# A change to a kernel

A Trainium2 kernel in Tile for eight cores. Each change is traced through the code before it is run; then its result is given, and at the end why.

## The inputs

From the reference program:

~~~python
kernel_name = 'mk_seq_preln_d1_jaxref_r2_2a0788'
~~~

The reference program's inputs, by name, type and shape, before any split over the cores:

~~~text
L0_attn_x: bfloat16 [4, 2048, 512]
L0_attn_Wq: bfloat16 [512, 1024]
L0_attn_Wk: bfloat16 [512, 1024]
L0_attn_Wv: bfloat16 [512, 1024]
L0_attn_Wo: bfloat16 [1024, 512]
L0_attn_Wa: bfloat16 [512, 16]
L0_attn_ba: bfloat16 [16]
L0_ffn_CB: bfloat16 [512, 512]
L0_ffn_SCB: bfloat16 [512]
L0_ffn_bias: bfloat16 [512]
~~~

## The kernel

This version passes the check below.

~~~python
from contextlib import ExitStack, nullcontext
import ml_dtypes
import numpy as np
from concourse import bass, mybir
from concourse.libnrt import PhysicalAddress, get_dma_mask_from_physical, logical_to_physical_core_id
BF = mybir.dt.bfloat16
F16 = mybir.dt.float16
F32 = mybir.dt.float32
AF = mybir.ActivationFunctionType
OP = mybir.AluOpType
ENG = mybir.EngineType
P = 128
D = 512
H = 16
NC = 8
BIG = 60000.0
PIECES = [(c, 0, D) for c in range(NC - 1)] + [(NC - 1, 0, 256), (NC - 1, 256, D)]
def input_shard_spec():
    return {"L0_attn_x": (("core_a", "core_b"), "hbm", None)}
def _peer(arm, r):
    lg = arm.logical - arm.logical % 8 + r
    ph = logical_to_physical_core_id(lg, arm.node_id_4, trn_type="TRN2")
    return ph, PhysicalAddress.from_phys(ph, node_id=arm.node_id_4)
def _popcount(m):
    return bin(m).count("1")
def _consts():
    t = np.arange(P)
    rh = np.zeros((96, H, P), np.float32)
    for b in range(H):
        rh[b, b, :] = -1
        rh[16 + b, b, :] = -1
    rh[32, :, :] = 1
    for m in range(1, 64):
        rh[32 + m, :, :] = ((t % 64) < m)[None, :]
    lh = np.zeros((64, 2, P), np.float32)
    lh[0, 0, 64:] = -BIG
    for m in range(1, 64):
        lh[m, 0, m] = -BIG
        lh[m, 1, 64 + m] = -BIG
    lh = np.repeat(lh[:, :, None, :], NC, axis=2)
    return rh.reshape(96, H * P).astype(np.float16), lh.reshape(64, 2 * NC * P).astype(np.float16)
def kernel(tc, ins, outs):
    nc = tc.nc
    x_d = ins["L0_attn_x"][0]
    out = outs[0].rearrange("b (h n) d -> (b h) n d", h=2)
    t_np = np.arange(P)
    every = nc.dram_tensor("gathered", [8, NC * P, D], BF)
    e_d = nc.dram_tensor("exp_l", [H, NC * P], BF)
    diag_d = nc.dram_tensor("diag_l", [NC, 2, H, H, P], F16)
    rh_n, lh_n = _consts()
    with ExitStack() as es:
        pool = lambda name, bufs=1, **k: es.enter_context(tc.sbuf_pool(name=name, bufs=bufs, **k))
        cst = pool("cst")
        keep = pool("keep")
        sm = pool("small", 4)
        work = pool("work", 2)
        ps = es.enter_context(tc.psum_pool(name="ps", bufs=1))
        mmt = lambda shape, dt=F32: ps.tile(shape, dt, name="mm", bufs=4)
        bigt = lambda: ps.tile([P, 2, 512], F32, name="big", bufs=2)
        nc.scalar.preload_act_table_set("natural_log_exp_and_others")
        xs = keep.tile([P, NC, D], BF, name="xs")
        xv = x_d.rearrange("(c p) d -> p c d", p=P)
        t8k = lambda shape: work.tile(shape, BF, name="t8k", bufs=5)
        t1k = lambda shape: work.tile(shape, BF, name="t1k", bufs=4)
        t4k = lambda shape, dt=BF: work.tile(shape, dt, name="t4k", bufs=9)
        wk = t8k([P, 4, 1024])
        wq = t8k([P, 4, 1024])
        wv = t8k([P, 4, 1024])
        cbf = t4k([P, 4, D])
        wview = {k: ins[k].rearrange("(o p) n -> p o n", p=P) for k in ("L0_attn_Wq", "L0_attn_Wk", "L0_attn_Wv", "L0_attn_Wo")}
        def wload(t, name, half):
            s = slice(half * 512, half * 512 + 512)
            nc.sync.dma_start(out=t[:, :, s], in_=wview[name][:, :, s])
        nc.sync.dma_start(out=xs[:, 0, :], in_=xv[:, 0, :])
        nc.sync.dma_start(out=xs[:, 1:3, :], in_=xv[:, 1:3, :])
        wload(wv, "L0_attn_Wv", 0)
        nc.sync.dma_start(out=xs[:, 3:5, :], in_=xv[:, 3:5, :])
        nc.sync.dma_start(out=xs[:, 5:8, :], in_=xv[:, 5:8, :])
        wload(wv, "L0_attn_Wv", 1)
        rh = [keep.tile([P, H, P], F16, name="rh%d" % k) for k in range(2)]
        for half in range(2):
            wload(wq, "L0_attn_Wq", half)
        for half in range(2):
            wload(wk, "L0_attn_Wk", half)
        scb = cst.tile([P, 4], BF, name="scb")
        nc.sync.dma_start(out=scb[:], in_=ins["L0_ffn_SCB"].rearrange("(o p) -> p o", p=P))
        nc.sync.dma_start(
            out=diag_d[:].rearrange("c k b e i -> (c k b) (e i)"),
            in_=nc.inline_tensor(np.zeros((1, H * P), np.float16), "c_zero")[0].partition_broadcast(2 * NC * H),
        )
        lh = keep.tile([P, 2, NC, P], F16, name="lh")
        nc.sync.dma_start(
            out=lh[64:128].rearrange("p a c j -> p (a c j)"), in_=nc.inline_tensor(lh_n, "c_lh")[:]
        )
        rh_c = nc.inline_tensor(rh_n, "c_rh")
        for k in range(2):
            nc.sync.dma_start(out=rh[k][32:128].rearrange("p h i -> p (h i)"), in_=rh_c[:])
        bias = cst.tile([P, D], BF, name="bias")
        nc.sync.dma_start(out=bias[:], in_=ins["L0_ffn_bias"][:].partition_broadcast(P))
        nc.sync.dma_start(out=cbf[:], in_=ins["L0_ffn_CB"].rearrange("(o p) k -> p o k", p=P))
        ident = cst.tile([P, P], BF, name="ident")
        nc.scalar.dma_start(out=ident[:], in_=nc.inline_tensor(np.eye(P, dtype=ml_dtypes.bfloat16), "c_ident")[:])
        wa = keep.tile([P, 4, H], BF, name="wa")
        nc.scalar.dma_start(out=wa[:], in_=ins["L0_attn_Wa"].rearrange("(o p) n -> p o n", p=P))
        ba2 = cst.tile([P, H], BF, name="ba2")
        nc.scalar.dma_start(out=ba2[:], in_=ins["L0_attn_ba"][:].partition_broadcast(P))
        tri = cst.tile([P, P], F16, name="tri")
        nc.scalar.dma_start(
            out=tri[:], in_=nc.inline_tensor((t_np[:, None] <= t_np[None, :]).astype(np.float16), "c_tri")[:]
        )
        ones = cst.tile([P, P], F16, name="ones")
        nc.gpsimd.memset(ones[:], 1.0)
        eps_ln = cst.tile([P, 1], F32, name="eps_ln")
        nc.gpsimd.memset(eps_ln[:], 1e-5)
        one_c = cst.tile([P, 1], F32, name="one_c")
        nc.gpsimd.memset(one_c[:], 1.0)
        gat = {
            gi: keep.tile([P, 7, b - a], BF, name="gat%d" % gi) for gi, (c, a, b) in enumerate(PIECES) if c >= NC - 3
        }
        sin = keep.tile([P, 8, 65], F32, name="sin")
        nc.gpsimd.memset(sin[:], 0.0)
        v1 = keep.tile([P, NC, H, 65], BF, name="v1")
        nc.gpsimd.memset(v1[:, :, :, 64:65], 1.0)
        sl = keep.tile([P, NC - 1, 8, 65], BF, name="sl")
        cc = es.enter_context(
            tc.collective(replica_groups=[list(range(8))], shared_outs=[sin[:], every[:]] + [g[:] for g in gat.values()], sems=1 + len(PIECES))
        )
        xnt = keep.tile([P, 4, NC * P], BF, name="xnt")
        ktok, kpair = {}, [None]
        kt = keep.tile([P, 8, NC * P], BF, name="kt")
        cbt = keep.tile([P, 4, D], BF, name="cbt")
        w_all = keep.tile([P, NC, H], F32, name="w_all")
        dpair = keep.tile([P, NC, 8], F32, name="dpair")
        ppair = keep.tile([P, NC, 8], F32, name="ppair")
        fin = xs
        es.enter_context(tc.manual_schedule(engines={ENG.PE}))
        def layernorm(src, dst, tag, st=None, after=None):
            if st is None:
                st = sm.tile([P, 6], F32, name="st_" + tag)
                with tc.issue_after(after.ins) if after else nullcontext():
                    nc.vector.bn_stats(st[:], src)
            mv = sm.tile([P, 2], F32, name="mv_" + tag)
            nc.vector.bn_aggr(mv[:], st[:])
            lv = sm.tile([P, 1], F32, name="lv_" + tag)
            nc.scalar.activation(lv[:], mv[:, 1:2], AF.Ln, bias=eps_ln[:])
            rs = sm.tile([P, 1], F32, name="rs_" + tag)
            nc.scalar.activation(rs[:], lv[:], AF.Exp, scale=-0.5)
            return nc.vector.tensor_scalar(dst, src, mv[:, 0:1], rs[:], OP.subtract, OP.mult)
        last_dve = [None]
        def elu1(dst, src):
            e = t1k([P, D])
            nc.scalar.activation(e[:], src, AF.Exp)
            nc.vector.tensor_scalar(e[:], e[:], 1.0, None, OP.min)
            last_dve[0] = nc.vector.scalar_tensor_tensor(dst, src, 1.0, e[:], OP.add, OP.max)
        junk = mmt([P, D])
        for _ in range(40):
            nc.tensor.matmul(junk[:, 0:P], ones[:], ones[:], start=True, stop=True)
        gate = bigt()[:].rearrange("p a n -> p (a n)")
        xn_t, norm = {}, {}
        def stage_ln(c):
            xn_t[c] = t1k([P, D])
            norm[c] = layernorm(xs[:, c, :], xn_t[c][:], "a", after=norm.get(c - 2))
        def stage_t(c):
            tp = mmt([P, 4, P], BF)
            for o in range(4):
                nc.tensor.transpose(tp[:, o, :], xn_t[c][:, o * P : o * P + P], ident[:])
            nc.scalar.copy(xnt[:, :, c * P : c * P + P], tp[:])
        def stage_gate(c):
            for o in range(4):
                nc.tensor.matmul(
                    gate[:, c * H : c * H + H], xnt[:, o, c * P : c * P + P], wa[:, o, :], start=o == 0, stop=o == 3
                )
        def project(w, c, half):
            p = mmt([P, D])
            for o in range(4):
                nc.tensor.matmul(
                    p[:], xnt[:, o, c * P : c * P + P], w[:, o, half * 512 : half * 512 + 512], start=o == 0, stop=o == 3
                )
            return p
        def stage_k(c, half):
            p = project(wk, c, half)
            if half == 0:
                if c % 2 == 0:
                    kpair[0] = t4k([P, 2, 1024])
                ktok[c] = kpair[0][:, c % 2]
            elu1(ktok[c][:, half * 512 : half * 512 + 512], p[:])
        def stage_kt(c):
            tp = mmt([P, 8, P], BF)
            for p in range(8):
                nc.tensor.transpose(tp[:, p, :], ktok[c][:, p * P : p * P + P], ident[:])
            nc.scalar.copy(kt[:, :, c * P : c * P + P], tp[:])
        lh2 = keep.tile([P, 2, NC, H], F16, name="lh2")
        def stage_la():
            ba2f = cst.tile([P, H], F32, name="ba2f")
            nc.vector.tensor_scalar(ba2f[:], ba2[:], 2.0, None, OP.add)
            zb = work.tile([P, NC, H], F32, name="zb", bufs=1)
            nc.vector.tensor_tensor(
                zb[:], gate[:, 0:128].rearrange("p (c h) -> p c h", h=H),
                ba2f[:].unsqueeze(1).to_broadcast([P, NC, H]), OP.add,
            )
            za = work.tile([P, NC, H], F32, name="za", bufs=1)
            nc.scalar.activation(za[:], zb[:], AF.Abs)
            nc.scalar.activation(za[:], za[:], AF.Exp, scale=-1.0)
            nc.scalar.activation(za[:], za[:], AF.Ln, bias=one_c[:])
            la = work.tile([P, NC, H], F32, name="la", bufs=1)
            nc.vector.scalar_tensor_tensor(la[:], zb[:], 0.0, za[:], OP.min, OP.subtract)
            nc.vector.tensor_scalar(la[:], la[:], -87.0, None, OP.max)
            nc.vector.tensor_copy(lh2[:, 0], la[:])
            nc.vector.tensor_tensor(lh2[:, 1], la[:], lh2[:, 0], OP.subtract)
        def stage_lmm():
            lt = bigt()
            for c in range(NC):
                for part in range(2):
                    nc.tensor.matmul(
                        lt[0:16, c // 4, (c % 4) * P : (c % 4) * P + P], lh2[:, part, c, :], tri[:],
                        start=part == 0, stop=part == 1,
                    )
            ltv = lt[0:16].rearrange("p a n -> p (a n)")
            nd = NC * P
            hl = t4k([H, 2, nd], F16)
            nc.vector.tensor_copy(hl[:, 0], ltv[:, 0:nd])
            nc.vector.tensor_tensor(hl[:, 1], ltv[:, 0:nd], hl[:, 0], OP.subtract)
            for part in range(2):
                nc.sync.dma_start(
                    out=bass.AP(
                        tensor=diag_d, offset=part * H * H * P,
                        ap=[[(H + 1) * P, H], [2 * H * H * P, NC], [1, P]],
                    ),
                    in_=hl[:, part].rearrange("p (c i) -> p c i", i=P),
                )
            for part in range(2):
                for a in range(2):
                    nc.sync.dma_start(
                        out=lh[32 + 16 * part : 48 + 16 * part, a],
                        in_=hl[:, part].rearrange("p (c i) -> p c i", i=P),
                    )
            for k, mat in ((1, tri), (2, ones)):
                for part in range(2):
                    nc.tensor.matmul(
                        gate[:, k * 128 : k * 128 + 128], mat[:], lh2[:, part], start=part == 0, stop=part == 1
                    )
            el = t4k([H, NC * P])
            nc.scalar.activation(el[:], ltv, AF.Exp)
            nc.sync.dma_start(out=e_d[:], in_=el[:])
            lsb = work.tile([P, NC, H], F32, name="zb", bufs=1)
            nc.vector.tensor_copy(lsb[:], gate[:, 128:256].rearrange("p (c h) -> p c h", h=H))
            tsb = work.tile([P, NC, H], F32, name="la", bufs=1)
            nc.vector.tensor_copy(tsb[:], gate[:, 256:384].rearrange("p (c h) -> p c h", h=H))
            nc.vector.tensor_tensor(w_all[:], tsb[:], lsb[:], OP.subtract)
            nc.scalar.activation(w_all[:], w_all[:], AF.Exp)
            cum = work.tile([P, NC, H], F32, name="za", bufs=1)
            nc.gpsimd.memset(cum[:, 0, :], 0.0)
            for c in range(1, NC):
                nc.gpsimd.tensor_tensor(cum[:, c, :], cum[:, c - 1, :], tsb[:, c - 1, :], OP.add)
            for dst, src in ((dpair, tsb), (ppair, cum)):
                for par in range(2):
                    rows = slice(par * 64, par * 64 + 64)
                    nc.scalar.activation(
                        dst[rows], src[rows].rearrange("p c (i r) -> p c i r", r=2)[:, :, :, par], AF.Exp
                    )
        qt, qe, em = {}, {}, {}
        def stage_em(t2):
            em[t2] = t8k([P, 8, 512])
            ev = e_d[:].rearrange("(i r) n -> r i n", r=2)
            for par in range(2):
                nc.sync.dma_start(
                    out=em[t2][par * 64 : par * 64 + 64], in_=ev[par, :, t2 * 512 : t2 * 512 + 512].partition_broadcast(64)
                )
            qe[t2] = em[t2]
        def stage_q(t2, p):
            if p == 0:
                qt[t2] = t8k([P, 8, 512])
            pp = mmt([P, D])
            for o in range(4):
                nc.tensor.matmul(
                    pp[:], wq[:, o, p * P : p * P + P], xnt[:, o, t2 * 512 : t2 * 512 + 512], start=o == 0, stop=o == 3
                )
            elu1(qt[t2][:, p, :], pp[:])
        def stage_qe(t2, p):
            eng = nc.gpsimd if p % 2 or t2 else nc.vector
            eng.tensor_tensor(qe[t2][:, p, :], qt[t2][:, p, :], em[t2][:, p, :], OP.mult)
        dsb, at = {}, {}
        def stage_rh(c):
            nc.sync.dma_start(
                out=rh[c % 2][0:32].rearrange("p h i -> p (h i)"), in_=diag_d[c].rearrange("k b e i -> (k b) (e i)")
            )
        def stage_d(c, g):
            if g == 0:
                dsb[c] = t4k([P, 2, 2, 4, P])
            for par in range(2):
                dp = mmt([P, 4, P])
                for a in range(2):
                    mv = rh[c % 2][:, g * 8 + par : g * 8 + 8 : 2, a * 64 : a * 64 + 64]
                    nc.tensor.matmul(dp[:, :, a * 64 : a * 64 + 64], lh[:, a, c, :], mv, start=True, stop=True)
                nc.scalar.activation(dsb[c][:, g, par], dp[:], AF.Exp)
            if g == 1 and c + 2 < NC:
                stage_rh(c + 2)
        def stage_sc(c, g):
            t2, tl, tg = c // 4, slice((c % 4) * P, (c % 4) * P + P), slice(c * P, c * P + P)
            sc = bigt()
            scv = sc[:].rearrange("p r (i n) -> p r i n", n=P)
            for i in range(4):
                p = g * 4 + i
                for par in range(2):
                    rows = slice(par * 64, par * 64 + 64)
                    nc.tensor.matmul(scv[:, par, i, :], kt[rows, p, tg], qt[t2][rows, p, tl], start=True, stop=True)
            a = at[c, g] = dsb[c][:, g]
            nc.vector.tensor_tensor(a, scv, a, OP.mult)
        vw = {}
        def stage_v(c, half):
            p = project(wv, c, half)
            nc.scalar.copy(v1[:, c, half * 8 : half * 8 + 8, 0:64], p[:].rearrange("p (h d) -> p h d", d=64))
        def stage_vw(c):
            vw[c] = work.tile([P, H, 65], BF, name="vw", bufs=2)
            nc.gpsimd.tensor_tensor(
                vw[c][:], v1[:, c, :, :], w_all[:, c, :].unsqueeze(2).to_broadcast([P, H, 65]), OP.mult
            )
        s32 = [None]
        def stage_u(c):
            u = bigt()
            for p in range(8):
                for par in range(2):
                    h = 2 * p + par
                    nc.tensor.matmul(
                        u[par * 64 : par * 64 + 64, p // 4, (p % 4) * 65 : (p % 4) * 65 + 65],
                        ktok[c][:, h * 64 : h * 64 + 64], vw[c][:, h, :], start=True, stop=True,
                    )
            uv = u[:, :, 0:260].rearrange("p a (i d) -> p a i d", d=65)
            s_new = work.tile([P, 8, 65], F32, name="s32")
            sv = s_new[:].rearrange("p (a i) d -> p a i d", a=2)
            if c == 0:
                nc.vector.tensor_copy(sv, uv)
            else:
                tmp = work.tile([P, 8, 65], F32, name="s_tmp", bufs=1)
                nc.gpsimd.tensor_tensor(
                    tmp[:], s32[0][:], dpair[:, c, :].unsqueeze(2).to_broadcast([P, 8, 65]), OP.mult
                )
                nc.vector.tensor_tensor(sv, uv, tmp[:].rearrange("p (a i) d -> p a i d", a=2), OP.add)
            s32[0] = s_new
            if c + 1 < NC:
                nc.scalar.copy(sl[:, c, :, :], s_new[:])
        def exchange():
            s_out = s32[0]
            for arm in tc.SwitchCoreId([ENG.Pool], n=256):
                r = arm.logical % 8
                if r % 2 == 0:
                    ph, pa = _peer(arm, r + 1)
                    cc.remote_dma(
                        sin[:], s_out[:], remote_sem=cc.sems[0], pid=pa.pnc, routing_id=pa.rid,
                        dma_engine_mask=get_dma_mask_from_physical(arm.pa.phys, ph),
                    )
                else:
                    cc.wait_entry_barrier(synchronizes=[sin[:]])
                    ph, _ = _peer(arm, r - 1)
                    cc.wait_inc(cc.sems[0], _popcount(get_dma_mask_from_physical(ph, arm.pa.phys)), acquire=[sin[:]])
        def scale_cb():
            with tc.issue_after(last_dve[0].ins):
                scf = cst.tile([P, 4], F32, name="scf")
                nc.vector.tensor_scalar(scf[:], scb[:], 1.0 / 127.0, None, OP.mult)
                for o in range(4):
                    nc.vector.tensor_scalar(cbf[:, o, :], cbf[:, o, :], scf[:, o : o + 1], None, OP.mult)
        def stage_cb(o):
            tp = mmt([P, 4, P], BF)
            for k in range(4):
                nc.tensor.transpose(tp[:, k, :], cbf[:, o, k * P : k * P + P], ident[:])
            nc.scalar.copy(cbt[:, :, o * P : o * P + P], tp[:])
        sx, on, ot, x1t, x1b, yn, ynt = {}, {}, {}, {}, {}, {}, {}
        def stage_sx(c):
            sx[c] = work.tile([P, 8, 65], BF, name="sx")
            if c == 0:
                nc.gpsimd.tensor_copy(sx[c][:], sin[:])
                return
            st = work.tile([P, 8, 65], F32, name="s_tmp", bufs=1)
            nc.gpsimd.tensor_tensor(st[:], sin[:], ppair[:, c, :].unsqueeze(2).to_broadcast([P, 8, 65]), OP.mult)
            nc.gpsimd.tensor_tensor(sx[c][:], st[:], sl[:, c - 1, :, :], OP.add)
        def new_on(c):
            both = t4k([P, 2, 1024])
            on[c], ot[c] = both[:, 0], both[:, 1].rearrange("p (k n) -> p k n", n=P)
        def stage_av(c, groups):
            t2, tl = c // 4, slice((c % 4) * P, (c % 4) * P + P)
            if 0 in groups:
                new_on(c)
            ovs = {g: bigt() for g in groups}
            for g in groups:
                for i in range(4):
                    p = g * 4 + i
                    for par in range(2):
                        rows = slice(par * 64, par * 64 + 64)
                        nc.tensor.matmul(
                            ovs[g][:, par, i * 65 : i * 65 + 65], qe[t2][rows, p, tl], sx[c][rows, p, :],
                            start=i == 0, stop=False, skip_group_check=True,
                        )
            for g in groups:
                ov = ovs[g]
                for i in range(4):
                    for par in range(2):
                        h = g * 8 + 2 * i + par
                        nc.tensor.matmul(
                            ov[:, par, i * 65 : i * 65 + 65], at[c, g][:, par, i, :], v1[:, c, h, :],
                            start=False, stop=i == 3, skip_group_check=True,
                        )
                o4 = ov[:, :, 0:260].rearrange("p r (i d) -> p r i d", d=65)
                den = sm.tile([P, 2, 4], F32, name="den")
                nc.vector.tensor_scalar(den[:], o4[:, :, :, 64], 1e-6, None, OP.add)
                nc.vector.reciprocal(den[:], den[:])
                nc.vector.tensor_tensor(
                    on[c][:, g * 512 : g * 512 + 512].rearrange("p (i r d) -> p r i d", r=2, d=64),
                    o4[:, :, :, 0:64], den[:].unsqueeze(3).to_broadcast([P, 2, 4, 64]), OP.mult,
                )
        def stage_ot(c):
            tp = mmt([P, 8, P], BF)
            for p in range(8):
                nc.tensor.transpose(tp[:, p, :], on[c][:, p * P : p * P + P], ident[:])
            nc.scalar.copy(ot[c], tp[:])
        wo = [None]
        def load_wo():
            wo[0] = t8k([P, 8, D])
            nc.sync.dma_start(out=wo[0][:], in_=wview["L0_attn_Wo"])
        def stage_wo(c, mid):
            x1 = work.tile([P, D], BF, name="x1")
            parts = [(0, D)] if c + 1 < NC else [(0, 256), (256, D)]
            st = sm.tile([P, len(parts), 6], F32, name="st_b%d" % len(parts))
            for k, (a, b) in enumerate(parts):
                yp = mmt([P, b - a])
                for p in range(8):
                    if p == 4 and k + 1 == len(parts):
                        mid()
                    nc.tensor.matmul(yp[:], ot[c][:, p, :], wo[0][:, p, a:b], start=p == 0, stop=p == 7)
                nc.vector.tensor_tensor(x1[:, a:b], yp[:], xs[:, c, a:b], OP.add)
                nc.vector.bn_stats(st[:, k, :], x1[:, a:b])
            yn[c] = work.tile([P, D], BF, name="yn")
            layernorm(x1[:], yn[c][:], "b", st)
            x1b[c] = work.tile([P, D], F32, name="x1b")
            nc.gpsimd.tensor_tensor(x1b[c][:], x1[:], bias[:], OP.add)
        def stage_ynt(c):
            ynt[c] = work.tile([P, 4, P], BF, name="ynt")
            step = 4 if c + 1 < NC else 2
            for q in range(0, 4, step):
                tp = mmt([P, step, P], BF)
                for o in range(step):
                    nc.tensor.transpose(tp[:, o, :], yn[c][:, (q + o) * P : (q + o) * P + P], ident[:])
                copy = nc.vector.tensor_copy if q else nc.scalar.copy
                copy(ynt[c][:, q : q + step], tp[:])
        def stage_ffn(c):
            for gi, (ch, a, b) in enumerate(PIECES):
                if ch != c:
                    continue
                fp = mmt([P, b - a])
                for o in range(4):
                    nc.tensor.matmul(fp[:], ynt[c][:, o, :], cbt[:, o, a:b], start=o == 0, stop=o == 3)
                nc.vector.tensor_tensor(fin[:, c, a:b], fp[:], x1b[c][:, a:b], OP.add)
                store(gi, c, a, b)
        def store(gi, c, a, b):
            rows = slice(c * P, c * P + P)
            for arm in tc.SwitchCoreId([ENG.Pool, ENG.SP], n=256):
                r = arm.logical % 8
                if r:
                    ph, pa = _peer(arm, 0)
                    cc.remote_dma(
                        gat[gi][:, r - 1, :] if gi in gat else every[r, rows, a:b],
                        fin[:, c, a:b],
                        remote_sem=cc.sems[1 + gi], pid=pa.pnc, routing_id=pa.rid,
                        dma_engine_mask=get_dma_mask_from_physical(arm.pa.phys, ph),
                    )
                else:
                    n = sum(_popcount(get_dma_mask_from_physical(_peer(arm, s)[0], arm.pa.phys)) for s in range(1, 8))
                    nc.sync.dma_start(out=out[0, rows, a:b], in_=fin[:, c, a:b])
                    if gi in gat:
                        cc.wait_inc(cc.sems[1 + gi], n, acquire=[gat[gi][:]])
                        nc.sync.dma_start(
                            out=out[1:8, rows, a:b].rearrange("r p d -> p r d"), in_=gat[gi][:]
                        )
                    else:
                        cc.wait_inc(cc.sems[1 + gi], n, acquire=[every[:, rows, a:b]])
                        nc.sync.dma_start(out=out[1:8, rows, a:b], in_=every[1:8, rows, a:b])
        for c in range(3):
            stage_ln(c)
        stage_t(0)
        stage_t(1)
        for c in range(NC):
            if c + 3 < NC:
                stage_ln(c + 3)
            stage_gate(c)
            stage_v(c, 0)
            if c + 2 < NC:
                stage_t(c + 2)
        stage_la()
        nc.gpsimd.memset(lh[0:32], 1.0)
        for c in range(NC):
            stage_v(c, 1)
            if c == 4:
                stage_lmm()
                stage_em(0)
                stage_rh(0)
                stage_rh(1)
            stage_q(0, c)
        sc_list = [(c, g) for c in range(NC) for g in range(2)]
        d_list = [(c, g) for c in range(NC) for g in range(2)]
        sc_next = lambda: stage_sc(*sc_list.pop(0)) if sc_list else None
        d_next = lambda: stage_d(*d_list.pop(0)) if d_list else None
        for c in range(NC):
            stage_k(c, 0)
            if c >= 2:
                stage_u(c - 2)
            if c >= 1:
                d_next()
            stage_k(c, 1)
            if c >= 2:
                sc_next()
            if c >= 1:
                stage_kt(c - 1)
            stage_vw(c)
            stage_qe(0, c)
            if c == 5:
                scale_cb()
        stage_em(1)
        stage_u(NC - 2)
        stage_q(1, 0)
        sc_next()
        stage_kt(NC - 1)
        stage_q(1, 1)
        stage_u(NC - 1)
        exchange()
        d_next()
        stage_q(1, 2)
        stage_q(1, 3)
        sc_next()
        stage_sx(0)
        stage_sx(1)
        stage_q(1, 4)
        d_next()
        sc_next()
        stage_q(1, 5)
        stage_cb(0)
        stage_q(1, 6)
        stage_av(0, [0])
        stage_cb(1)
        stage_q(1, 7)
        load_wo()
        for p in range(8):
            stage_qe(1, p)
        stage_av(0, [1])
        stage_cb(2)
        d_next()
        stage_sx(2)
        stage_cb(3)
        sc_next()
        d_next()
        nop = lambda: None
        for k in range(1, NC):
            more = len(sc_list) > 0
            if more:
                sc_next()
                d_next()
            stage_ot(k - 1)
            if k + 2 < NC:
                stage_sx(k + 2)
            stage_av(k, [0] if more else [0, 1])
            if k >= 3:
                stage_ffn(k - 3)
            if more:
                sc_next()
                d_next()
            if k == NC - 1:
                stage_ynt(k - 2)
            stage_wo(k - 1, (lambda: stage_av(k, [1])) if more else nop)
            if 2 <= k < NC - 1:
                stage_ynt(k - 2)
        stage_ot(NC - 1)
        stage_ffn(NC - 3)
        stage_wo(NC - 1, lambda: stage_ynt(NC - 2))
        stage_ffn(NC - 2)
        stage_ynt(NC - 1)
        stage_ffn(NC - 1)
~~~

## The check

Each version is built for the chip and then run in the instruction-level simulator with its race detector on. The run must end, and the outputs must be finite and agree with the reference within bounds. A version can fail by a data race, a semaphore race, a deadlock, NaN or inf, wrong values, a read of memory that it has not written, or a refusal by the build. The simulator fills memory that was never written with NaN and refuses most reads of bytes that still belong to an earlier tile. Tile gives a tile its slot at its first write; tiles of one tag take their slots in the order in which the code first writes them, while other ready work may be reordered; a deadlock over slots is found when the kernel is built.

## Change 1, to the kernel above

~~~diff
--- before.py
+++ after.py
@@ -129,6 +129,8 @@
         ktok, kpair = {}, [None]
         kt = keep.tile([P, 8, NC * P], BF, name="kt")
         cbt = keep.tile([P, 4, D], BF, name="cbt")
+        for k in range(4):
+            nc.sync.dma_start(out=cbt[:, k, :], in_=ins["L0_ffn_CB"][:, k * P : k * P + P], transpose=True)
         w_all = keep.tile([P, NC, H], F32, name="w_all")
         dpair = keep.tile([P, NC, 8], F32, name="dpair")
         ppair = keep.tile([P, NC, 8], F32, name="ppair")
~~~

### Trace

1. The diff has one hunk. After `cbt = keep.tile([P, 4, D], BF, name="cbt")` it adds four `nc.sync.dma_start(..., transpose=True)` for k = 0..3. Each reads DRAM `ins["L0_ffn_CB"][:, k*P : k*P+P]` and writes `cbt[:, k, :]`. No pool, tag, PSUM bank or explicit semaphore changes. `cbt` already existed, so there is no growth in space.

2. Shapes. `cbf` is loaded by `rearrange("(o p) k -> p o k", p=P)` into `[P, 4, D]`, so CB is [512, 512]. For k = 0 the source is rows 0..511, columns 0..127, giving [512, 128]; its transpose is [128, 512], which matches `cbt[:, 0, :]`. For k = 2 the columns are 256..383 and for k = 3 they are 384..511, both in bounds.

3. Dtype and engine. The passing load of CB into the BF tile `cbf` is issued from `nc.sync`. The Trainium skill's DMA page allows a cast only from GpSimd, so CB is bf16. The same page asks of a transpose: HWDGE, SBUF destination, 2-byte dtype, a partition count that is a multiple of 16, and 32-byte alignment. SP is HWDGE, there are 128 partitions, and slice k begins k × 512 × 2 = 1024k bytes into the tile, a multiple of 32. SBUF padding is in multiples of 32 B per partition, so the tile base is aligned too. The operands are legal.

4. Who else writes `cbt`? `stage_cb(o)` does `nc.scalar.copy(cbt[:, :, o * P : o * P + P], tp[:])`. For o = 0 it covers columns 0..127 of all four k slices, and o = 3 covers columns 384..511. Calls for o = 0, 1, 2 and 3 all stand in the schedule, so all 4 × 512 columns are rewritten. Each copy overlaps all four new DMAs: a write after write between the DMA queue and ScalarE. Tile records these accesses on the tile and makes the copies wait for DMA completion. No race follows.

5. Do unscaled values survive? The DMA leaves cbt[j, k, n] = CB[n, kP+j]. `stage_cb` writes the same layout from `cbf` after `scale_cb` has multiplied by scb/127. The first reader is `stage_ffn(0)`, called at k = 3 of the last loop, after `stage_cb(3)`. It reads the scaled values, because the copies come later in trace order than the DMAs. The first write is dead, and the values are unchanged.

6. Slots. `keep` has one buffer and the tag `cbt` is used once. An earlier first write therefore takes no slot from another tile. The new DMAs read only an input and take a slot that no other tile uses, so they cannot close a slot cycle. The PE manual order contains no new instruction.

7. Can two transpose streams corrupt each other? All four are issued from SP, and no other DMA in the kernel has `transpose=True`. They form one stream, and the hazard of two streams does not arise.

8. Transposes beside remote writes: the skill's page on hangs warns of a hard DMA hang when crossbar transposes are in flight with remote writes sent or received, semaphore-only writes included. The kernel has `cc.remote_dma` in `exchange()` and in `store()`, and the collective's ready signals. Sends: Tile serializes transposes against remote-DMA sends, so the send in `exchange()` waits for the four transposes. Arrivals: an odd core receives into `sin`, which it has shared since its memset; nothing printed ties that readiness to its own transposes. In time, however, the transposes read only an input and sit near the start of SP's work, while the sender must first finish `stage_u(NC - 1)`.

9. The ready signals are the tighter case: they can leave and arrive early, while the transposes are in flight, and they might close a cycle of cores. How the collective orders them against transposes, or whether the builder rejects the combination, is not in the printed lines. This place stays open as a risk of a refusal or a hang, not as a shown fault.

10. SP neighbours: the new DMAs follow the `cbf` load and precede the `diag_d` stores of `stage_lmm`. They have no input wait that could block the queue for ever. `store()` on SP comes far later.

11. Weighing: shapes, dtype, alignment, overwrite order and slots all close. The riskiest new access is the transposed write into `cbt` in a kernel with remote writes. Its overlap with `stage_cb` closes on the tracked copy `nc.scalar.copy(cbt[:, :, ...], tp[:])`; its overlap with sends closes on Tile's serialization. The open remainder is the ready signals, where a build refusal ranks above a hang. The forecast is a redundant but harmless preload that passes.

Verdict before the run: it passes the check (chance of passing: 60 in 100).

### Result

The version failed with a data race.

~~~text
   bass_rust.RaceCondition: Serialization hazard on a cycle of cores: each core sends the next a remote DMA, all can be in flight at once, and on each core one crossbar transpose can be in flight together with the DMA that arrives and the one it sends.
   core 0 > core 1: I-161 (complete once core 1's semaphore $255 >= 10); core 1's transpose I-166 (complete once core 1's semaphore $120 >= 48)
   core 1 > core 0: I-161 (complete once core 0's semaphore $255 >= 4); core 0's transpose I-166 (complete once core 0's semaphore $120 >= 48)
~~~

## Trying a fix

Step 9 names this fault. `I-161`, on cores 0 and 1 and completed at `$255` counts 10 and 4, is likely the ready signal of `tc.collective`. Transpose `I-166`, complete at `$120 >= 48`, follows that opening. A repair must finish each core's transposes before its first signal.

~~~diff
--- before.py
+++ after.py
@@ -123,4 +123,7 @@
         nc.gpsimd.memset(v1[:, :, :, 64:65], 1.0)
         sl = keep.tile([P, NC - 1, 8, 65], BF, name="sl")
+        cbt = keep.tile([P, 4, D], BF, name="cbt")
+        for k in range(4):
+            nc.sync.dma_start(out=cbt[:, k, :], in_=ins["L0_ffn_CB"][:, k * P : k * P + P], transpose=True)
         cc = es.enter_context(
             tc.collective(replica_groups=[list(range(8))], shared_outs=[sin[:], every[:]] + [g[:] for g in gat.values()], sems=1 + len(PIECES))
@@ -129,7 +132,4 @@
         ktok, kpair = {}, [None]
         kt = keep.tile([P, 8, NC * P], BF, name="kt")
-        cbt = keep.tile([P, 4, D], BF, name="cbt")
-        for k in range(4):
-            nc.sync.dma_start(out=cbt[:, k, :], in_=ins["L0_ffn_CB"][:, k * P : k * P + P], transpose=True)
         w_all = keep.tile([P, NC, H], F32, name="w_all")
         dpair = keep.tile([P, NC, 8], F32, name="dpair")
~~~

With the four transposes ahead of `tc.collective`, Tile's serialization of transposes against later sends should hold each core's signal until they complete, so no core sends while transposing and the cycle opens. Tile sizes and count stay the same. The risk is that ready signals are not treated as sends and leave early all the same; then the same message returns. The ordinary order of sends makes a pass likelier. Chance of passing: 72 in 100.

The patched version passed the check.

The run confirms that placing the transposes ahead of `tc.collective` clears the report, so the patch cures the fault; it was not run on a chip. That `I-161` is a ready signal stays a guess at left-out lines, though the result fits it. "A repair must finish each core's transposes before its first signal" is too strong: an order on one of its two cores would open the reported cycle, though other pairs of cores may close cycles of their own, and transposes that wait until the signals have landed would also do. All four transposes stay; their overlap with their own core's signal is given up.

## Why change 1 failed

The rule that decides is in the Trainium skill's page on debugging hangs, as a working model: remote writes that can all be in flight at once must not close a cycle of cores with a transpose in flight on each. A write that only raises a semaphore counts. Before the change the kernel had no crossbar transpose, and that alone protected it: `cbt` was filled by PE transposes in `stage_cb`, and signals may cross freely between cores that transpose nothing. On a chip the page gives a hard DMA hang as the symptom; the failing version was not run on one.

The trace in hindsight. Step 9 reached the right place, "The ready signals are the tighter case", and then left it open as "not in the printed lines". The rule cited in step 8 was enough for a failing forecast: semaphore-only writes count, and the condition asks for writes that can all be in flight at once, not for writes that must be. The collective opens over all eight cores ahead of the four transposes, and no printed line orders a peer's arrival against them. The forecast then treated an unclosed risk as a pass.

Step 8 argued from time: transposes "near the start of SP's work", the sender late. Being early in a queue bounds no completion. It also leaned on Tile serializing transposes against sends, which leaves arrivals uncovered.

Step 11 ranked a refusal above a hang and named no race. Steps 2, 4, 5 and 7 hold on the printed code.

To carry over. When a DMA transpose is added to a kernel whose cores write to each other, check every remote write that arrives as well as every one sent, ready signals included, for an order that keeps it apart from the transpose. Enough of these orders must stand that no cycle of cores or of SEngines can close. An early place in the queue is not such an order, but a place before the collective opens can supply one.
